# A change to a kernel

A Trainium2 kernel in Tile. Each change is traced through the code before it is run; then its result is given, and at the end why.

## The kernel

This version passes the check below. Parts that the changes do not touch are left out, as marked.

~~~python
from contextlib import ExitStack
import concourse.bass as bass
import concourse.tile as tile
from concourse import mybir
from concourse.masks import make_identity
from concourse._compat import with_exitstack
F32 = mybir.dt.float32
AF = mybir.ActivationFunctionType
ALU = mybir.AluOpType
AX = mybir.AxisListType
P = 128
HEADS = 8
T = 4
WITHIN = "within"
class TensorInOrder:
    def __init__(self, tc):
        self.tc, self.us = tc, 0.0
    def matmul(self, out, lhsT, rhs, **kw):
        ins = self.tc.nc.tensor.matmul(out, lhsT, rhs, **kw)
        self.tc.keep_in_program_order(ins)
        n = 1
        for size in rhs.shape[1:]:
            n *= size
        if min(lhsT.shape[0], lhsT.shape[1]) <= 32:
            self.us += (n / 1.2 + 97) / 2e3
        elif min(lhsT.shape[0], lhsT.shape[1]) <= 64:
            self.us += (n / 1.2 + 54) / 1e3
        else:
            self.us += 2 * max(n / 1.2, 109) / 1e3
    def transpose(self, out, in_, ident):
        ins = self.tc.nc.tensor.transpose(out, in_, ident)
        self.tc.keep_in_program_order(ins)
        self.us += 0.109
class VectorBehind:
    def __init__(self, tc):
        self.tc, self.last, self.bound = tc, None, None
    def __getattr__(self, name):
        def call(*args, **kw):
            self.last = getattr(self.tc.nc.vector, name)(*args, **kw).ins
            if self.bound is not None:
                self.behind(self.last, self.bound)
            return self.last
        return call
    def behind(self, ins, other):
        kind = mybir.DependencyInfo(mybir.DependencyClass.NoSync, mybir.DependencyReason.DATA)
        self.tc.add_manual_dep(ins, other.name, kind, reason="order on VectorE")
    def close(self):
        self.bound = self.last
class Fill:
    def __init__(self, done, *parts):
        self.done, self.parts, self.open, self.us = done, list(parts), False, 0.0
    def add(self, *parts):
        self.parts += parts
    def blocked(self):
        return not self.parts or any(
            not w() if callable(w) else w not in self.done
            for w in getattr(self.parts[0], "needs", ())
        )
    def step(self, pe):
        if self.blocked():
            return False
        before = pe.us
        at = next(self.parts[0], self)
        self.us += pe.us - before
        self.open = at is WITHIN
        if at is self:
            self.parts.pop(0)
        return True
class Stage:
    def __init__(self, done, what, gen, *needs):
        self.done, self.what, self.gen, self.needs = done, what, gen, needs
    def __iter__(self):
        return self
    def __next__(self):
        self.needs = ()
        try:
            return next(self.gen)
        except StopIteration:
            self.done.add(self.what)
            raise
class Slots:
    def __init__(self, done, pool, number):
        self.done, self.pool = done, pool
        self.users = [set() for _ in range(number)]
    def free(self, n):
        return lambda: sum(u <= self.done for u in self.users) >= n
    def tile(self, shape, name, users):
        at = next(i for i, u in enumerate(self.users) if u <= self.done)
        self.users[at] = set(users)
        return self.pool.tile(shape, F32, tag=f"slot{at}", name=name)
class Mix:
    hurry = False
    def __init__(self, pe, *fills):
        self.pe, self.fills, self.at = pe, [[f, w, f.us] for f, w in fills], None
    def step(self):
        if self.at is not None and self.at.open:
            return self.at.step(self.pe)
        for f, w, us in sorted(self.fills, key=lambda x: (x[0].us - x[2]) / x[1]):
            if f.step(self.pe):
                self.at = f
                return True
        return False
    def run(self, us=None):
        while us is None or us > 0:
            before = self.pe.us
            if not self.step():
                return 0.0
            if us is not None:
                us -= self.pe.us - before
        return us
    def until(self, done, what):
        while what not in done:
            for f, _, _ in self.fills:
                if any(getattr(p, "what", None) == what for p in f.parts):
# ... lines 115 to 117 left out
                    if not f.step(self.pe) and what not in done and not self.step():
                        Mix.hurry = True
                        assert f.step(self.pe), what
                        Mix.hurry = False
                    break
            else:
                assert what in done, what
@with_exitstack
# ... lines 126 to 139 left out
):
# ... lines 141 to 143 left out
    B, S, H = x.shape
    NTOK, CAD = enc.shape[1], enc.shape[2]
    NK = NTOK - T
    D = H // HEADS
    NCH = H // P
    NCC = CAD // P
    NST = S // P
    NSB = S // 512
    HALF = H // 2
    SCALE = float(D) ** -0.5
    NUM, DEN = CAD - 1, S - 1
    T1 = T - 1
    Y = HEADS * T1
    D2 = 2 * D
    R = D2 - P
    G = 32
    ONE = Y + T
    const = ctx.enter_context(tc.tile_pool(name="const", bufs=1))
    xrow = ctx.enter_context(tc.tile_pool(name="xrow", bufs=4))
    xqp = ctx.enter_context(tc.tile_pool(name="xqp", bufs=1))
    hbm = ctx.enter_context(tc.tile_pool(name="hbm", bufs=2, space=bass.MemoryType.DRAM))
    done = set()
    slots = Slots(done, xqp, NSB + 1)
    ps_m = ctx.enter_context(tc.tile_pool(name="ps_m", bufs=3, space=bass.MemoryType.PSUM))
    ps_a = ctx.enter_context(tc.tile_pool(name="ps_a", bufs=1, space=bass.MemoryType.PSUM))
    def dma(out, in_):
        tc.keep_in_program_order(nc.sync.dma_start(out, in_))
# ... lines 171 to 174 left out
    def mm_tile(name, pool=None):
        if pool is None:
            pool = ps_turns[ps_turn[0] % len(ps_turns)]
            ps_turn[0] += 1
        return pool.tile([P, 512], F32, tag="mm", name=name)
    on = ["A"]
    turn = [0]
    def evacuate(dst, src):
        turn[0] += 1
        if on[0][turn[0] % len(on[0])] == "A":
            nc.scalar.copy(dst, src)
        else:
            dve.tensor_copy(dst, src)
    ident = const.tile([P, P], F32, name="ident")
    make_identity(nc, ident)
    def band(t, pattern, width, base=0):
        nc.gpsimd.memset(t, 1.0)
        nc.gpsimd.affine_select(
            out=t, in_=t, compare_op=ALU.is_ge, fill=0.0,
            base=base, pattern=pattern, channel_multiplier=1,
        )
        nc.gpsimd.affine_select(
            out=t, in_=t, compare_op=ALU.is_ge, fill=0.0,
            base=width - 1 - base, pattern=[[-a, n] for a, n in pattern], channel_multiplier=-1,
        )
    side = const.tile([P, 2], F32, name="side")
    band(side, [[-D, 2]], D)
    quarter = const.tile([P, 4], F32, name="quarter")
    band(quarter, [[-R, 4]], R)
    halves = const.tile([P, 2], F32, name="halves")
    nc.gpsimd.tensor_tensor(halves, quarter[:, :2], quarter[:, 2:], ALU.add)
    ones4 = const.tile([P, 4], F32, name="ones4")
    band(ones4, [[-G, 4]], 1, -ONE)
    ones = const.tile([P, 1], F32, name="ones")
    dve.tensor_reduce(ones, ones4, AX.X, ALU.add)
    VH = 2 * R
    VR = D - VH
    side2 = const.tile([P, 2], F32, name="side2")
    band(side2, [[-VH, 2]], VH)
    eighth = const.tile([P, HEADS], F32, name="eighth")
    band(eighth, [[-VR, HEADS]], VR)
    s2f = const.tile([P, NCC, HEADS, T], F32, name="s2f")
    nc.gpsimd.memset(s2f, 0.0)
    wq_sb = const.tile([P, NCH, H], F32, name="wq_sb")
    wq4 = const.tile([P, NCH, P], F32, name="wq4")
    wout_sb = const.tile([P, NCH, H], F32, name="wout_sb")
    wyz = const.tile([P, B, 4, 2, G], F32, name="wyz")
    wyz4 = const.tile([P, B, 4, G], F32, name="wyz4")
    nc.gpsimd.memset(wyz, 0.0)
    nc.gpsimd.memset(wyz4, 0.0)
    kpad = const.tile([P, B, 3 * 4, NK], F32, name="kpad")
    vpad = [const.tile([P, HEADS, VH + 2 * VR], F32, name=f"vpad_{b}") for b in range(B)]
    y_sb = const.tile([P, NST, HEADS, G], F32, name="y_sb")
    N2 = 3 * G + 2 * B * T
    w2_sb = const.tile([N2 + 1, H], F32, name="w2_sb")
    p2pad = const.tile([P, NCC, P], F32, name="p2pad")
    cap = ctx.enter_context(tc.tile_pool(name="cap", bufs=1))
    small = ctx.enter_context(tc.tile_pool(name="small", bufs=3))
    sp_stack = ExitStack()
    sp = sp_stack.enter_context(tc.tile_pool(name="setup", bufs=1))
    ctx_sb = sp.tile([NTOK, B, CAD], F32, name="ctx_sb")
    dma(ctx_sb, enc.rearrange("b t c -> t b c"))
    wqca_sb = sp.tile([T, H], F32, name="wqca_sb")
    dma(wqca_sb, Wq_ca)
    def by_chunk(t):
        g = t.rearrange("p (c d) -> p c d", c=4)
        return g[:, :, :P], g[:, :, P:]
    def load_x(b, st, name):
        t = xrow.tile([P, H], F32, tag="x", name=f"{name}_{b}_{st}")
        dma(t, x[b, st * P : (st + 1) * P, :])
        return t
    def block_rows(name):
        return xrow.tile([P, 4 * H], F32, tag="xz", name=name, bufs=1)
    ca0 = const.tile([P, 2, CAD], F32, name="ca0")
    def load_ca(b):
        nc.gpsimd.memset(ca0, 0.0)
        for g in range(4):
            for u in range(2):
                row = G * g + Y
                nc.gpsimd.dma_start(ca0[row : row + T, u, :], enc[b, NK:, :])
    load_ca(0)
    w_c = {}
    def load_w(name, w):
        w_c[name] = sp.tile([P, NCC, H], F32, tag="w", name=f"w_{name}", bufs=3)
        dma(w_c[name], w.rearrange("(c p) n -> p c n", p=P))
    rows_of = block_rows("xz").rearrange("p (k n) -> p k n", k=4)
    for k in range(4):
        dma(rows_of[:, k], x[0, k * P : (k + 1) * P, :])
    for c in range(4):
        dma(wq_sb[:, c, :], Wq[D2 * c : D2 * c + P, :])
    for g in range(4):
        dma(wq_sb[R * g : R * (g + 1), 4, :], Wq[D2 * g + P : D2 * (g + 1), :])
    load_w("kca", Wk_ca)
    load_w("k", Wk)
    def columns(t, last):
        dve.tensor_copy(
            last.rearrange("p n (g d) -> p n g d", g=4),
            t.rearrange("p n (g d) -> p n g d", g=4)[:, :, :, P:],
        )
        return lambda i, c: t[:, i, D2 * c : D2 * c + P] if c < 4 else last[:, i, :]
    ctxT = sp.tile([P, NCC, B, NTOK], F32, name="ctxT")
    caT = sp.tile([P, NCC, G], F32, name="caT")
    cadT = sp.tile([P, NCC, G], F32, name="cadT")
    blk = {}
    for name in ("k", "v"):
        blk[name] = sp.tile([P, 2, 4, G], F32, name=f"blk_{name}")
    for t in (caT, cadT, blk["k"], blk["v"]):
        nc.gpsimd.memset(t, 0.0)
    wqcaT = sp.tile([P, NCH, T], F32, name="wqcaT")
    def setup_first():
        for cc in range(NCC):
            pt = mm_tile(f"pt_ctx_{cc}")
            for b in range(B):
                transpose(
                    pt[:, b * NTOK : (b + 1) * NTOK], ctx_sb[:, b, cc * P : (cc + 1) * P], ident
                )
            evacuate(ctxT[:, cc, :, :].rearrange("p b t -> p (b t)"), pt[:, : B * NTOK])
        ca = ctxT[:, :, :, NK:]
        dve.tensor_copy(caT[:, :, : B * T].rearrange("p c (b t) -> p c b t", b=B), ca)
        dve.tensor_tensor(
            cadT[:, :, : B * T1].rearrange("p c (b t) -> p c b t", b=B),
            ca[:, :, :, 1:], ca[:, :, :, :1].to_broadcast([P, NCC, B, T1]), ALU.subtract,
        )
    def setup_z():
        pw = mm_tile("pt_wqca")
        rest = sp.tile([T, P], F32, name="wqca_rest")
        dve.tensor_copy(rest.rearrange("p (g d) -> p g d", g=4), by_chunk(wqca_sb)[1])
        for c in range(NCH):
            src = wqca_sb[:, D2 * c : D2 * c + P] if c < 4 else rest
            transpose(pw[:, c * T : (c + 1) * T], src, ident[:T, :T])
        dve.tensor_copy(wqcaT.rearrange("p c t -> p (c t)"), pw[:, : NCH * T])
        spread_yz(wqcaT.rearrange("p (c x) t -> p c x t", x=1).to_broadcast([P, NCH, B, T]), Y)
    def spread_yz(w, k0):
        k1 = k0 + w.shape[3]
        for b in range(B):
            for j in range(2):
                dve.tensor_scalar(
                    wyz[:, b, :, j, k0:k1], w[:, :4, b, :], side[:, j : j + 1], None, ALU.mult
                )
                dve.tensor_scalar(
                    wyz4[:, b, 2 * j + 1, k0:k1], w[:, 4, b, :], halves[:, j : j + 1], None,
                    ALU.mult,
                )
    wq_of = columns(wq_sb, wq4)
    def by_groups(name, rows, w):
        pg = mm_tile(name)
        for cc in range(NCC):
            for g in range(4):
                matmul(
                    pg[G * g : G * (g + 1), :D2], rows[:, cc, :], w[:, cc, D2 * g : D2 * (g + 1)],
                    start=(cc == 0), stop=(cc == NCC - 1), skip_group_check=True,
                )
        return pg
    def groups_turned(name, t, n):
        pt = mm_tile(name)
        transpose(pt[:, :P], t[:, :P], ident)
        for g in range(4):
            matmul(
                pt[R * g : R * (g + 1), P : P + n], t[:, P:], ident[:, G * g : G * g + n],
                start=True, stop=True, skip_group_check=True,
            )
        return pt[:, :P].rearrange("p (c k) -> p c k", c=4), pt[:, P : P + n]
    def by_blocks(name, *products):
        for to, rhs, first in products:
            for c in range(4):
                matmul(
                    to[G * c : G * (c + 1)], blk[name][:, 0, c, :], rhs(c),
                    start=first, stop=False, skip_group_check=True,
                )
        for to, rhs, _ in products:
            matmul(
                to, blk[name][:, 1].rearrange("p g k -> p (g k)"), rhs(4),
                start=False, stop=True, skip_group_check=True,
            )
    def setup_a2():
        pg = by_groups("p2_kca", cadT, w_c["kca"])
        k2 = sp.tile([P, D2], F32, name="k2")
        evacuate(k2, pg[:, :D2])
        yield 2.0
        load_w("vca", Wv_ca)
        wqT = []
        for i in range(NCH):
            if i < 4:
                t = xrow.tile([P, H], F32, tag="x", name=f"wqT_{i}")
            else:
                t = sp.tile([P, H], F32, name=f"wqT_{i}")
            wqT.append(t.rearrange("p (c s) -> p c s", c=NCH))
            for c0, c1 in ((0, 4), (4, NCH)):
                pt = mm_tile(f"pt_wq_{i}_{c0}")
                for c in range(c0, c1):
                    transpose(pt[:, (c - c0) * P : (c - c0 + 1) * P], wq_of(i, c), ident)
                evacuate(
                    wqT[i][:, c0:c1], pt[:, : (c1 - c0) * P].rearrange("p (c s) -> p c s", s=P)
                )
            yield 1.5
            if i == 0:
                most, rest = groups_turned("pt_k2", k2, B * T1)
                for j in range(2):
                    k0 = T1 * j
                    dve.tensor_scalar(
                        blk["k"][:, 0, :, : B * 2 * T1].rearrange("p c (b k) -> p c b k", b=B)[
                            :, :, :, k0 : k0 + T1
                        ],
                        most[:, :, : B * T1].rearrange("p c (b t) -> p c b t", b=B),
                        side[:, j : j + 1], None, ALU.mult,
                    )
                dve.tensor_tensor(
                    blk["k"][:, 1, :, : B * 2 * T1].rearrange("p c (b k) -> p c b k", b=B)[
                        :, :, :, T1:
                    ],
                    rest.rearrange("p (x b t) -> p x b t", x=1, b=B).to_broadcast([P, 4, B, T1]),
                    quarter.rearrange("p (g x y) -> p g x y", x=1, y=1).to_broadcast(
                        [P, 4, B, T1]
                    ),
                    ALU.mult,
                )
                yield 1.5
        a2 = sp.tile([P, NCH * P], F32, name="a2")
        pa = [mm_tile("pa2_0", ps_a), mm_tile("pa2_1")]
        by_blocks(
            "k",
            *[(pa[i // 4][:, i % 4 * P : (i % 4 + 1) * P], lambda c, t=wqT[i]: t[:, c], i % 4 == 0)
              for i in range(NCH)],
        )
        nc.scalar.copy(a2[:, : 4 * P], pa[0])
        dve.tensor_copy(a2[:, 4 * P :], pa[1][:, :P])
        yield 1.5
        for c0, c1 in ((0, 4), (4, NCH)):
            pt = mm_tile(f"pt_a2_{c0}")
            for c in range(c0, c1):
                transpose(pt[:, (c - c0) * P : (c - c0 + 1) * P], a2[:, c * P : (c + 1) * P], ident)
            for b in range(B):
                n = 2 * T1
                w = pt[:, : (c1 - c0) * P].rearrange("p (c g k) -> p c g k", g=4, k=G)
                spread_chunks(w[:, :, :, n * b : n * (b + 1)], b, c0)
    def spread_chunks(w, b, c0):
        for j in range(2):
            of = (side if c0 == 0 else halves)[:, j : j + 1]
            if c0 == 0:
                to = wyz[:, b, :, j, :Y].rearrange("p c (g k) -> p c g k", g=4)
            else:
                to = wyz4[:, b, 2 * j + 1, :Y].rearrange("p (x g k) -> p x g k", x=1, g=4)
            dve.tensor_scalar(to, w, of, None, ALU.mult)
    query = const.tile([P, NST], mybir.dt.uint32, name="query")
    def setup_rows():
        STEPS = P * NUM // DEN + 1
        steps = sp.tile([P, NST, STEPS], F32, name="steps")
        nc.gpsimd.memset(steps, 1.0)
        first = sp.tile([P, NST], F32, name="first")
        for st in range(NST):
            q0 = st * P * NUM // DEN
            nc.gpsimd.memset(first[:, st : st + 1], float(q0))
            nc.gpsimd.affine_select(
                out=steps[:, st], in_=steps[:, st], compare_op=ALU.is_ge, fill=0.0,
                base=NUM * P * st - DEN * (q0 + 1), pattern=[[-DEN, STEPS]], channel_multiplier=NUM,
            )
        counted = sp.tile([P, NST], F32, name="counted")
        dve.tensor_reduce(counted, steps, AX.X, ALU.add)
        dve.tensor_tensor(counted, counted, first, ALU.add)
        dve.tensor_copy(query, counted)
    def setup_keys():
        load_w("v", Wv)
        k_of = columns(w_c["k"], sp.tile([P, NCC, P], F32, tag="w4", name="k4"))
        for c in range(NCH):
            pk = mm_tile(f"pk_{c}")
            for cc in range(NCC):
                matmul(
                    pk[:, : B * NTOK],
                    k_of(cc, c),
                    ctxT[:, cc, :, :].rearrange("p b t -> p (b t)"),
                    start=(cc == 0),
                    stop=(cc == NCC - 1),
                )
            pk3 = pk[:, : B * NTOK].rearrange("p (b t) -> p b t", b=B)[:, :, :NK]
            for i in range(2 if c < 4 else 4):
                of = side[:, i : i + 1] if c < 4 else quarter[:, i : i + 1]
                dve.tensor_scalar(kpad[:, :, 2 * c + i, :], pk3, of, None, ALU.mult)
            yield
        setup_rows()
    def load_wout():
        by_head = Wout.rearrange("(c j d) n -> j d c n", c=4, j=2)
        for j in range(2):
            dma(wout_sb[VH * j : VH * (j + 1), :4, :], by_head[j, :VH])
        for h in range(HEADS):
            dma(
                wout_sb[VR * h : VR * (h + 1), 4, :], Wout[D * h + VH : D * (h + 1), :]
            )
        dma(w2_sb[N2:, :], b_out[None, :])
        yield from ()
    def setup_values():
        def spread(dst, src, u):
            s4 = src.rearrange("p (h d) -> p h d", h=4)
            d4 = dst[:, 4 * u : 4 * u + 4, :]
            evacuate(d4[:, :, :VH], s4[:, :, :VH])
            for j in range(2):
                evacuate(
                    d4.rearrange("p (g j) d -> p g j d", j=2)[
                        :, :, j, VH + VR * j : VH + VR * (j + 1)
                    ],
                    s4.rearrange("p (g j) d -> p g j d", j=2)[:, :, j, VH:],
                )
        pg = by_groups("pvca", caT, w_c["vca"])[:, :D2].rearrange("p (j d) -> p j d", j=2)
        vca = sp.tile([P, D2], F32, name="vca")
        evacuate(vca[:, :P].rearrange("p (j d) -> p j d", j=2), pg[:, :, :VH])
        evacuate(vca[:, P:].rearrange("p (j d) -> p j d", j=2), pg[:, :, VH:])
        yield
        most, rest = groups_turned("pt_vca", vca, B * T)
        for j in range(2):
            k0 = T * j
            dve.tensor_scalar(
                blk["v"][:, 0, :, : B * 2 * T].rearrange("p c (b k) -> p c b k", b=B)[
                    :, :, :, k0 : k0 + T
                ],
                most[:, :, : B * T].rearrange("p c (b t) -> p c b t", b=B),
                side2[:, j : j + 1], None, ALU.mult,
            )
        for b in range(B):
            n = 2 * T
            dve.tensor_tensor(
                blk["v"][:, 1, :, n * b : n * (b + 1)].rearrange("p g (j t) -> p g j t", j=2),
                rest[:, T * b : T * (b + 1)].rearrange("p (x y t) -> p x y t", x=1, y=1).to_broadcast(
                    [P, 4, 2, T]
                ),
                eighth.rearrange("p (g j x) -> p g j x", g=4, x=1).to_broadcast([P, 4, 2, T]),
                ALU.mult,
            )
        yield
        for b in range(B):
            nc.gpsimd.memset(vpad[b], 0.0)
            for u in range(2):
                pv = mm_tile(f"pv_{b}_{u}")
                for cc in range(NCC):
                    matmul(
                        pv[:, :HALF],
                        ctxT[:, cc, b, :],
                        w_c["v"][:, cc, u * HALF : (u + 1) * HALF],
                        start=(cc == 0),
                        stop=(cc == NCC - 1),
                    )
                spread(vpad[b][:NK], pv[:NK, :HALF], u)
                yield
        for u in range(2):
            cols = slice(u * HALF, (u + 1) * HALF)
            pw = mm_tile(f"pw2_{u}")[:, :HALF]
            by_blocks("v", (pw, lambda c: wout_sb[:, c, cols], True))
            evacuate(w2_sb[:N2, cols], pw[:N2])
        yield
    late = ExitStack()
    pools = {}
    def open_late():
        for name, bufs in (("ea", 2), ("prod", 1), ("e", 2), ("ht", 5), ("eb", 1), ("pT", 1)):
            pools[name] = late.enter_context(tc.tile_pool(name=f"p_{name}", bufs=bufs))
# ... lines 527 to 532 left out
    def x_tile(b, sb, again):
        users = [] if again else [("yzT", b, sb)]
        users += [("q", b, sb)] if again or b == 0 else []
        t = slots.tile([P, 4, NCH, P], f"xt_{b}_{sb}", users)
        for kind in ("q",) if again else ("q", "yz") if b == 0 else ("yz",):
            xt[kind, b, sb] = t
        return t
    def x_first():
        t = x_tile(0, 0, False)
        flat = t.rearrange("p k c s -> p (k c s)")
        last = xrow.tile([P, H], F32, tag="x", name="x_last")[:, : 4 * P]
        last = last.rearrange("p (k s) -> p k s", k=4)
        for k in range(4):
            dve.tensor_copy(
                last[:, k, :].rearrange("p (g d) -> p g d", g=4), by_chunk(rows_of[:, k, :])[1]
            )
        for n in range(4 * NCH):
            k, c = divmod(n, NCH)
            if n % 4 == 0:
                pt = mm_tile(f"pt_x_{n // 4}")
            src = rows_of[:, k, D2 * c : D2 * c + P] if c < 4 else last[:, k, :]
            transpose(pt[:, n % 4 * P : (n % 4 + 1) * P], src, ident)
            if n % 4 == 3:
                evacuate(flat[:, (n - 3) * P : (n + 1) * P], pt)
    def x_load(b, sb, again):
        xi = block_rows(f"xi_{b}_{sb}")
        coming[:] = [pe.us, x_tile(b, sb, again), xi]
        most, rest = staged(xi)
        v = x[b, 512 * sb : 512 * (sb + 1), :].rearrange("(r s) (c d) -> s c r d", s=R, c=4)
        for i in range(4):
            rows = slice(R * i, R * (i + 1))
            dma(most[rows], v[:, :, :, R * i : R * (i + 1)])
            dma(rest[rows], v[:, i, :, P:])
        yield
    def staged(xi):
        return (
            xi[:, : 4 * 4 * P].rearrange("p (c r a) -> p c r a", c=4, a=R),
            xi[:, 4 * 4 * P :].rearrange("p (r a) -> p r a", a=R),
        )
    def x_turn(k):
        _, t, xi = coming
        most, rest = staged(xi)
        last = dve.last
        if k < 4:
            src = most[:, :, 4 * k : 4 * (k + 1)].rearrange("p c r a -> p c (r a)")
            dve.behind(dve.transpose(t[:, k, :4], src), last)
        else:
            src = rest.rearrange("p (k r) a -> p k (r a)", k=4)
            dve.behind(dve.transpose(t[:, :, 4], src), last)
            dve.close()
            coming.clear()
        yield
    def yz_block(b, sb):
        t = xt["yz", b, sb]
        yz = yz_of[b, sb] = cap.tile([P, 2, 512], F32, tag="yz", name=f"yz_{b}_{sb}", bufs=NSB + 1)
        ps = [mm_tile(f"pyz_{b}_{sb}_{u}") for u in range(2)]
        for c in range(4):
            half = slice(2 * G * (c % 2), 2 * G * (c % 2 + 1))
            matmul(
                ps[c // 2][half, :], wyz[:, b, c, :, :].rearrange("p j k -> p (j k)"), t[:, :, c, :],
                start=True, stop=False, skip_group_check=True,
            )
        for u in range(2):
            half = slice(2 * R * u, 2 * R * (u + 1))
            matmul(
                ps[u], wyz4[half, b, :, :].rearrange("p g k -> p (g k)"), t[half, :, 4, :],
# ... lines 599 to 604 left out
    def y_rows(b, sb):
        yz = yz_of[b, sb]
        for u in range(2):
            py = mm_tile(f"pt_y_{b}_{sb}_{u}")
            for k in range(4):
                transpose(py[:, k * P : (k + 1) * P], yz[:, u, k * P : (k + 1) * P], ident)
            evacuate(
                y_sb[:, 4 * sb : 4 * sb + 4, 4 * u : 4 * u + 4, :].rearrange("p s g k -> p s (g k)"),
                py.rearrange("p (s k) -> p s k", s=4),
            )
            yield
    def maxima(b, sq, mx, sb, gap):
        yz = yz_of[b, sb]
        for ct in range(NCC):
            for u in range(2):
                q4 = sq.tile([P, 4, 512], F32, tag="sq", name=f"s1_{b}_{sb}_{ct}_{u}")
# ... lines 621 to 632 left out
    def less_maxima(b, mx):
        mt = pools["ea"].tile([P, NCC, 2, P], F32, tag="ea", name=f"mt_{b}")
        nc.gpsimd.memset(mt, 0.0)
        mt_cols = mt.rearrange("p a j (g k) -> p (a j) g k", k=32)[:, :, :, ONE]
        dve.tensor_reduce(mt_cols, mx.rearrange("p a j g s -> p (a j) g s"), AX.X, ALU.max)
        yield 1.0
        for j in range(2):
            pm = mm_tile(f"pm_{b}_{j}")
            for ct in range(NCC):
                transpose(pm[:, ct * P : (ct + 1) * P], mt[:, ct, j, :], ident)
            dve.tensor_tensor(ca0[:, j, :], ca0[:, j, :], pm[:, :CAD], ALU.subtract)
        yield 1.0
    def contraction(b, sq, gap):
        prod = pools["prod"].tile([P, NCC, 2, 4, Y], F32, tag="prod", name=f"prod_{b}")
        nc.gpsimd.memset(p2pad, 0.0)
        nc.gpsimd.memset(p2pad[:, :, N2 : N2 + 1], 1.0)
        for j in range(2):
            acc = mm_tile(f"acc_{b}_{j}", ps_a)
            def contract(st, e):
                for g in range(4):
                    matmul(
                        acc[32 * g : 32 * (g + 1), :CAD],
                        y_sb[:, st, 4 * j + g, :],
                        e[:, g, :],
                        start=(st == 0),
                        stop=(st == NST - 1),
                    )
            last = None
            for st in range(NST):
                q4 = sq.tile([P, 4, 512], F32, tag="sq", name=f"s2_{b}_{j}_{st}")
# ... lines 663 to 670 left out
                e = pools["ea"].tile([P, 4, CAD], F32, tag="ea", name=f"ea_{b}_{j}_{st}")
# ... lines 672 to 677 left out
            accs = pools["ea"].tile([P, 4, CAD], F32, tag="ea", name=f"accs_{b}_{j}")[:, 0, :]
# ... lines 679 to 684 left out
            r = small.tile([P, NCC, 4], F32, tag="r1", name=f"r1_{b}_{j}")
            dve.reciprocal(r, p4[:, :, :, ONE])
            dve.tensor_tensor(
                prod[:, :, j, :, :], p4[:, :, :, :Y],
                r.unsqueeze(3).to_broadcast([P, NCC, 4, Y]), ALU.mult,
            )
            yield 0.0
        if b + 1 < B:
            load_ca(b + 1)
        for ct in range(NCC):
            dve.tensor_reduce(
                s2f[:, ct, :, 1:],
                prod[:, ct, :, :, :].rearrange("p j g (h t) -> p h t (j g)", t=T1),
                AX.X, ALU.add,
            )
        N = NCC * HEADS
        s2 = s2f.rearrange("p a h t -> p (a h) t")
        m2 = small.tile([P, N], F32, tag="m2", name=f"m2_{b}", bufs=1)
        dve.tensor_reduce(m2, s2, AX.X, ALU.max)
        p2 = small.tile([P, N, T], F32, tag="p2", name=f"p2_{b}", bufs=1)
        dve.tensor_tensor(p2, s2, m2.unsqueeze(2).to_broadcast([P, N, T]), ALU.subtract)
        nc.scalar.activation(p2, p2, AF.Exp, scale=SCALE)
        r2 = small.tile([P, N], F32, tag="r2", name=f"r2_{b}", bufs=1)
        dve.tensor_reduce(r2, p2, AX.X, ALU.add)
        dve.reciprocal(r2, r2)
        p2of = p2.rearrange("p (a g j) t -> p a g j t", a=NCC, j=2)
        r2of = r2.rearrange("p (a g j x) -> p a g j x", a=NCC, j=2, x=1)
        for j in range(2):
            k0 = 2 * T * b + T * j
            dve.tensor_tensor(
                p2pad[:, :, : 4 * G].rearrange("p a (g k) -> p a g k", g=4)[:, :, :, k0 : k0 + T],
                p2of[:, :, :, j, :],
                r2of[:, :, :, j, :].to_broadcast([P, NCC, 4, T]),
                ALU.mult,
            )
        yield 8.0
        pt = mm_tile(f"pt_p2_{b}", ps_a)
        for ct in range(NCC):
            transpose(
                pt[: N2 + 1, ct * P : (ct + 1) * P], p2pad[:, ct, : N2 + 1], ident,
            )
        p2T = pools["ea"].tile([P, 4, CAD], F32, tag="ea", name=f"p2T_{b}")[: N2 + 1, 0, :]
        nc.scalar.copy(p2T, pt[: N2 + 1, :CAD])
        yield 1.5
        o2_of[b] = hbm.tile([CAD, H], F32, tag=f"o2_{b}", name=f"o2_{b}", bufs=1)
        for ct in range(NCC):
            o2 = pools["ea"].tile([P, 4, CAD], F32, tag="ea", name=f"o2_{b}_{ct}")
            o2 = o2.rearrange("p g k -> p (g k)")[:, :H]
            for u in range(2):
                cols = slice(u * HALF, (u + 1) * HALF)
                po = mm_tile(f"po2_{b}_{ct}_{u}")
                matmul(
                    po[:, :HALF], p2T[:, ct * P : (ct + 1) * P], w2_sb[:, cols],
                    start=True, stop=True,
                )
                nc.scalar.copy(o2[:, cols], po[:, :HALF])
            dma(o2_of[b][ct * P : (ct + 1) * P, :], o2)
            yield 1.5
        done.add(("o2", b))
    def room(n):
        q_of[n] = slots.tile([P, NCH, 512], f"q_{n}", [("s", 2 * n), ("s", 2 * n + 1)])
        done.add(("room", n))
        yield from ()
    def queries(n, chunks):
# ... lines 749 to 751 left out
        if n == 0:
            first, chunks = chunks[:3], chunks[3:]
            pq = [mm_tile(f"pq_{n}_{c}") for c in first]
            for i in range(NCH):
                for c in first:
# ... lines 757 to 760 left out
            for c in first:
                evacuate(q_of[n][:, c, :], pq[c])
            yield
        for c in chunks:
            pq = mm_tile(f"pq_{n}_{c}")
            for i in range(NCH):
                matmul(
# ... lines 768 to 770 left out
                if i < NCH - 1:
                    yield WITHIN
            evacuate(q_of[n][:, c, :], pq)
            yield
    def tiles(m):
        b, m = divmod(m, NST // 2)
        return [(b, 2 * m + k) for k in range(2)]
    def scores(m):
        q = q_of[m // 2]
        before = None
        for b, st in tiles(m):
            rows = slice(st % 4 * P, (st % 4 + 1) * P)
            e = pools["e"].tile([P, HEADS, NTOK], F32, tag="e", name=f"p_{b}_{st}")
            for u in range(2):
                sc = mm_tile(f"sc_{b}_{st}_{u}")
                for i, c in enumerate((2 * u, 2 * u + 1, 4)):
                    to = sc[:, : 4 * NK].rearrange("p (i j k) -> p i j k", i=2, j=2)
                    n0 = 2 * c if c < 4 else 2 * (4 + u)
                    matmul(
                        to[:, i, :, :] if c < 4 else to[:, :, 1, :],
                        q[:, c, rows],
                        kpad[:, b, n0 : n0 + 2, :],
                        start=(i == 0),
                        stop=(i == 2),
                        skip_group_check=True,
                    )
                s4 = sc[:, : 4 * NK].rearrange("p (h k) -> p h k", k=NK)
                m = small.tile([P, 4], F32, tag="m", name=f"m_{b}_{st}_{u}")
                dve.tensor_reduce(m, s4, AX.X, ALU.max)
                dve.tensor_tensor(
                    e[:, 4 * u : 4 * u + 4, :NK], s4,
                    m.unsqueeze(2).to_broadcast([P, 4, NK]), ALU.subtract,
                )
                yield
            nc.scalar.activation(e[:, :, :NK], e[:, :, :NK], AF.Exp, scale=SCALE)
            nc.gpsimd.memset(e[:, :, NK:], 0.0)
            if before is not None:
                divided(*before)
            before = b, st, e
        yield
        divided(*before)
    def divided(b, st, e):
        last = dve.last
        et = e[:, :, :NK]
        r = small.tile([P, HEADS], F32, tag="r", name=f"r_{b}_{st}")
        dve.behind(dve.tensor_reduce(r, et, AX.X, ALU.add), last)
        dve.reciprocal(r, r)
        nc.gpsimd.tensor_tensor(et, et, r.unsqueeze(2).to_broadcast([P, HEADS, NK]), ALU.mult)
        e_of[b, st] = e
    def turned(m, wait=3):
        if m not in kept_of:
            turned_out(m)
        kept = kept_of.pop(m)
        for _ in range(wait):
            yield
        pT = pT_of[m] = pools["pT"].tile([P, 4, 2, HEADS, R], F32, tag="pT", name=f"pT_{m}")
        by_keys = kept.rearrange("(i b) j n -> j b i n", i=4)
        for j in range(4):
            dma(pT[R * j : R * (j + 1)].rearrange("p i k h a -> p i (k h a)"), by_keys[j])
        yield
    def turned_out(m):
        eb = pools["eb"].tile([P, 4, 2, HEADS, R], F32, tag="eb", name=f"eb_{m}")
        for k, at in enumerate(tiles(m)):
            last = dve.last
            ins = dve.transpose(eb[:, :, k], e_of.pop(at).rearrange("p h (j b) -> p j h b", j=4))
            dve.behind(ins, last)
        kept = kept_of[m] = hbm.tile([P, 4, 2 * HEADS * R], F32, tag="hbm", name=f"kept_{m}")
        dma(kept, eb.rearrange("p j k h a -> p j (k h a)"))
    def residual(m):
        xr_of[m] = [load_x(b, st, "xo") for b, st in tiles(m)]
        yield
        yield
        if ("o2", tiles(m)[0][0]) in done:
            for t, at in zip(xr_of[m], tiles(m)):
                add_second(t, *at)
            whole.add(m)
        yield
    def alone():
        return "adapter" in done
    def values(m):
        N = 2 * P
# ... lines 852 to 855 left out
        for c0, n in ((0, 2), (2, 2), (4, 1)):
            ph = mm_tile(f"ph_{m}_{c0}")
            for k in range(n):
                for h in (2 * (c0 + k), 2 * (c0 + k) + 1) if c0 < 4 else ():
                    half = slice(VH * (h % 2), VH * (h % 2 + 1))
                    matmul(
                        ph[half, k * N : (k + 1) * N], vpad[b][:, h, :VH], pT[:, :, :, h, :].rearrange("p i k a -> p k i a"),
                        start=True, stop=True, skip_group_check=True,
                    )
            for h in (0, 2, 4, 6, 1, 3, 5, 7) if c0 == 4 else ():
                quarter = slice(R * (h // 2), R * (h // 2 + 1))
                matmul(
                    ph[quarter, :N], vpad[b][:, h, VH:], pT[:, :, :, h, :].rearrange("p i k a -> p k i a"),
                    start=(h % 2 == 0), stop=(h % 2 == 1), skip_group_check=True,
                )
            t = pools["ht"].tile([P, n * N], F32, tag=f"ht{n}", name=f"hsT_{m}_{c0}", bufs=2)
            evacuate(t, ph[:, : n * N])
            hsT += [t[:, k * N : (k + 1) * N] for k in range(n)]
            if c0 == 4 or not alone():
                yield
        for k, (b, st) in enumerate(tiles(m)):
            rows = slice(k * P, (k + 1) * P)
            for u in range(2):
                cols = slice(u * HALF, (u + 1) * HALF)
                po = mm_tile(f"po_{b}_{st}_{u}")
                for c in range(NCH):
                    matmul(
                        po[:, :HALF], hsT[c][:, rows], wout_sb[:, c, cols],
                        start=(c == 0), stop=(c == NCH - 1),
                    )
                    if c == 2:
                        yield WITHIN
                dve.tensor_tensor(xr[k][:, cols], xr[k][:, cols], po[:, :HALF], ALU.add)
                yield
            if ("o2", b) in done:
                if m not in whole:
                    add_second(xr[k], b, st)
                for n in range(2 if m == units - 1 else 1):
                    cols = slice(n * HALF, (n + 1) * HALF if m == units - 1 else H)
                    dma(out[b, st * P : (st + 1) * P, cols], xr[k][:, cols])
            else:
                early_of[b, st] = hbm.tile([P, H], F32, tag="early", name=f"early_{b}_{st}", bufs=8)
                dma(early_of[b, st], xr[k])
    def add_second(t, b, st):
        nc.gpsimd.indirect_dma_start(
            out=t, out_offset=None, in_=o2_of[b],
            in_offset=bass.IndirectOffsetOnAxis(ap=query[:, st : st + 1], axis=0),
            compute_op=ALU.add,
        )
    def completed():
        tail = []
        for at in [at for at in early_of if ("o2", at[0]) in done][:4]:
            if len(tail) % 2 == 0:
                both = pools["ea"].tile([P, 4, CAD], F32, tag="ea", name=f"xe_{at[0]}_{at[1]}")
# ... lines 910 to 917 left out
        for _ in range(4):
            yield
        for t, b, st in tail:
            dma(out[b, st * P : (st + 1) * P, :], t)
        yield
    def stage(what, gen, *needs):
        return Stage(done, what, gen, *needs)
    def together(*live):
        live = list(live)
        while live:
            for g in list(live):
                at = WITHIN
                while at is WITHIN:
                    at = next(g, live)
                    if at is live:
                        live.remove(g)
                    else:
                        yield at
    def beside(first, second, n):
        left = [second]
        for k, at in enumerate(first):
# ... lines 939 to 948 left out
    def chain(*parts):
        for p in parts:
            yield from p
    def weave(main, fill, least=0.0):
        due = 0.0
        for gap in main:
            due = fill.run(max(due + gap, min(gap, least)))
    mx_of = {}
    sq_stack = ExitStack()
    sq = sq_stack.enter_context(tc.tile_pool(name="ps_sq", bufs=1, space=bass.MemoryType.PSUM))
    units = B * NST // 2
    def begin(b):
        mx_of[b] = small.tile([P, NCC, 2, 4, NSB], F32, tag="mx", name=f"mx_{b}", bufs=1)
    def out_soon(m):
        yield
        turned_out(m)
        yield
    def ahead(m):
        parts, needs, more = [], [], []
# ... lines 968 to 983 left out
    def unit(m, more, parts):
        if alone():
            yield from together(*more, beside(chain(*parts), values(m), 2))
        else:
            yield from together(*more, chain(*parts), values(m))
# ... lines 989 to 991 left out
    setup_z()
    def rows_stages(b, sb, *needs, again=False, after=24.0):
        return [
            stage(("load", b, sb), x_load(b, sb, again), lambda: not coming, *needs),
            *[
                stage(
                    (("again" if again else "x") if k == 4 else ("turned", k), b, sb), x_turn(k),
                    lambda k=k: Mix.hurry or pe.us > coming[0] + after + 0.6 * k,
                )
                for k in range(5)
            ],
        ]
    def yz_stages(b, sb, *needs):
        return [
            stage(("yzT", b, sb), yz_block(b, sb), *needs),
            stage(("yz", b, sb), y_rows(b, sb), lambda: Mix.hurry or pe.us > yz_at[b, sb] + 1.0),
        ]
    def early(n):
        needs = [("x", *blocks[n])] if n else []
        return stage(("q", *blocks[n]), queries(n, range(NCH)), slots.free(1), *needs)
    loads = [rows_stages(0, sb, after=18.0) for sb in range(1, NSB)]
    own = Fill(
        done,
        loads[0][0],
        stage("keys", setup_keys()),
        *loads[0][1:],
        loads[1][0],
# ... lines 1019 to 1047 left out
    on[0] = "AD"
# ... lines 1049 to 1058 left out
    on[0] = "A"
# ... lines 1060 to 1071 left out
    on[0] = "AD"
# ... lines 1073 to 1075 left out
    ps_rest = ctx.enter_context(tc.tile_pool(name="ps_r", bufs=4, space=bass.MemoryType.PSUM))
# ... lines 1077 to 1080 left out
_INS = [
# ... lines 1082 to 1084 left out
_OUTS = [((2, 2048, 640), "float32")]
def kernel(**inputs):
# ... lines 1087 to 1093 left out
    for name in _INS:
        a = _np.ascontiguousarray(inputs[name])
        arrays[f"in_{name}_dram"] = a
        args.append(nc.dram_tensor(f"in_{name}_dram", a.shape, _mybir.dt.from_np(a.dtype), kind="ExternalInput").ap())
    for i, (shape, dtype) in enumerate(_OUTS):
        dt = _mybir.dt.from_np(_np.dtype(dtype))
        args.append(nc.dram_tensor(f"out_{i}_dram", shape, dt, kind="ExternalOutput").ap())
# ... lines 1101 to 1106 left out
~~~

## The check

Each version is built for the chip and then run in the instruction-level simulator with its race detector on. The run must end, and the outputs must be finite and agree with the reference within bounds. A version can fail by a data race, a semaphore race, a deadlock, NaN or inf, wrong values, a read of memory that it has not written, or a refusal by the build. The simulator fills memory that was never written with NaN and refuses most reads of bytes that still belong to an earlier tile. Tile gives a tile its slot at its first write; tiles of one tag take their slots in the order in which the code first writes them, while other ready work may be reordered; a deadlock over slots is found when the kernel is built.

## Change 1, to the kernel above

~~~diff
--- before.py
+++ after.py
@@ -213,6 +213,8 @@
     band(side2, [[-VH, 2]], VH)
     eighth = const.tile([P, HEADS], F32, name="eighth")
     band(eighth, [[-VR, HEADS]], VR)
+    fourth = const.tile([P, 4], F32, name="fourth")
+    nc.gpsimd.tensor_tensor(fourth, eighth[:, :4], eighth[:, 4:], ALU.add)
     s2f = const.tile([P, NCC, HEADS, T], F32, name="s2f")
     nc.gpsimd.memset(s2f, 0.0)
     wq_sb = const.tile([P, NCH, H], F32, name="wq_sb")
@@ -222,7 +224,8 @@
     wyz4 = const.tile([P, B, 4, G], F32, name="wyz4")
     nc.gpsimd.memset(wyz, 0.0)
     nc.gpsimd.memset(wyz4, 0.0)
-    kpad = const.tile([P, B, 3 * 4, NK], F32, name="kpad")
+    kmain = const.tile([P, B, 4, NK], F32, name="kmain")
+    krest = const.tile([P, B, 2, 2, NK], F32, name="krest")
     vpad = [const.tile([P, HEADS, VH + 2 * VR], F32, name=f"vpad_{b}") for b in range(B)]
     y_sb = const.tile([P, NST, HEADS, G], F32, name="y_sb")
     N2 = 3 * G + 2 * B * T
@@ -267,11 +270,11 @@
     load_w("kca", Wk_ca)
     load_w("k", Wk)
     def columns(t, last):
-        dve.tensor_copy(
-            last.rearrange("p n (g d) -> p n g d", g=4),
-            t.rearrange("p n (g d) -> p n g d", g=4)[:, :, :, P:],
-        )
-        return lambda i, c: t[:, i, D2 * c : D2 * c + P] if c < 4 else last[:, i, :]
+        pairs = t.rearrange("p n (g d) -> p n g d", g=4)
+        rest = last.rearrange("p n (g j d) -> p n g j d", g=4, j=2)
+        dve.tensor_copy(rest[:, :, :, 0], pairs[:, :, :, :VR])
+        dve.tensor_copy(rest[:, :, :, 1], pairs[:, :, :, VR + P :])
+        return lambda i, c: t[:, i, D2 * c + VR : D2 * c + VR + P] if c < 4 else last[:, i, :]
     ctxT = sp.tile([P, NCC, B, NTOK], F32, name="ctxT")
     caT = sp.tile([P, NCC, G], F32, name="caT")
     cadT = sp.tile([P, NCC, G], F32, name="cadT")
@@ -334,6 +337,17 @@
                 start=True, stop=True, skip_group_check=True,
             )
         return pt[:, :P].rearrange("p (c k) -> p c k", c=4), pt[:, P : P + n]
+    def spread_rest(to, rest, t):
+        for b in range(B):
+            n = 2 * t
+            dve.tensor_tensor(
+                to[:, 1, :, n * b : n * (b + 1)].rearrange("p g (j t) -> p g j t", j=2),
+                rest[:, t * b : t * (b + 1)].rearrange("p (x y t) -> p x y t", x=1, y=1).to_broadcast(
+                    [P, 4, 2, t]
+                ),
+                eighth.rearrange("p (g j x) -> p g j x", g=4, x=1).to_broadcast([P, 4, 2, t]),
+                ALU.mult,
+            )
     def by_blocks(name, *products):
         for to, rhs, first in products:
             for c in range(4):
@@ -349,7 +363,9 @@
     def setup_a2():
         pg = by_groups("p2_kca", cadT, w_c["kca"])
         k2 = sp.tile([P, D2], F32, name="k2")
-        evacuate(k2, pg[:, :D2])
+        evacuate(k2[:, :P], pg[:, VR : VR + P])
+        evacuate(k2[:, P : P + VR], pg[:, :VR])
+        evacuate(k2[:, P + VR :], pg[:, VR + P : D2])
         yield 2.0
         load_w("vca", Wv_ca)
         wqT = []
@@ -376,18 +392,9 @@
                             :, :, :, k0 : k0 + T1
                         ],
                         most[:, :, : B * T1].rearrange("p c (b t) -> p c b t", b=B),
-                        side[:, j : j + 1], None, ALU.mult,
+                        side2[:, j : j + 1], None, ALU.mult,
                     )
-                dve.tensor_tensor(
-                    blk["k"][:, 1, :, : B * 2 * T1].rearrange("p c (b k) -> p c b k", b=B)[
-                        :, :, :, T1:
-                    ],
-                    rest.rearrange("p (x b t) -> p x b t", x=1, b=B).to_broadcast([P, 4, B, T1]),
-                    quarter.rearrange("p (g x y) -> p g x y", x=1, y=1).to_broadcast(
-                        [P, 4, B, T1]
-                    ),
-                    ALU.mult,
-                )
+                spread_rest(blk["k"], rest, T1)
                 yield 1.5
         a2 = sp.tile([P, NCH * P], F32, name="a2")
         pa = [mm_tile("pa2_0", ps_a), mm_tile("pa2_1")]
@@ -446,9 +453,11 @@
                     stop=(cc == NCC - 1),
                 )
             pk3 = pk[:, : B * NTOK].rearrange("p (b t) -> p b t", b=B)[:, :, :NK]
-            for i in range(2 if c < 4 else 4):
-                of = side[:, i : i + 1] if c < 4 else quarter[:, i : i + 1]
-                dve.tensor_scalar(kpad[:, :, 2 * c + i, :], pk3, of, None, ALU.mult)
+            if c < 4:
+                dve.tensor_copy(kmain[:, :, c, :], pk3)
+            for i in range(4 if c == 4 else 0):
+                of = fourth[:, i : i + 1]
+                dve.tensor_scalar(krest[:, :, i % 2, i // 2, :], pk3, of, None, ALU.mult)
             yield
         setup_rows()
     def load_wout():
@@ -488,16 +497,7 @@
                 most[:, :, : B * T].rearrange("p c (b t) -> p c b t", b=B),
                 side2[:, j : j + 1], None, ALU.mult,
             )
-        for b in range(B):
-            n = 2 * T
-            dve.tensor_tensor(
-                blk["v"][:, 1, :, n * b : n * (b + 1)].rearrange("p g (j t) -> p g j t", j=2),
-                rest[:, T * b : T * (b + 1)].rearrange("p (x y t) -> p x y t", x=1, y=1).to_broadcast(
-                    [P, 4, 2, T]
-                ),
-                eighth.rearrange("p (g j x) -> p g j x", g=4, x=1).to_broadcast([P, 4, 2, T]),
-                ALU.mult,
-            )
+        spread_rest(blk["v"], rest, T)
         yield
         for b in range(B):
             nc.gpsimd.memset(vpad[b], 0.0)
@@ -781,27 +781,31 @@
         for b, st in tiles(m):
             rows = slice(st % 4 * P, (st % 4 + 1) * P)
             e = pools["e"].tile([P, HEADS, NTOK], F32, tag="e", name=f"p_{b}_{st}")
+            sc = [mm_tile(f"sc_{b}_{st}_{u}") for u in range(2)]
+            for j in range(4):
+                for u in range(2):
+                    half = slice(VH * u, VH * (u + 1))
+                    matmul(
+                        sc[u][:, j * NK : (j + 1) * NK], q[half, j, rows], kmain[half, b, j, :],
+                        start=(j == 0), stop=False, skip_group_check=True,
+                    )
+            for k in range(2):
+                for a in range(2):
+                    u, half = (a + k) % 2, slice(VH * a, VH * (a + 1))
+                    matmul(
+                        sc[u][:, 2 * a * NK : 2 * (a + 1) * NK], q[half, 4, rows],
+                        krest[half, b, u].rearrange("p j k -> p (j k)"),
+                        start=False, stop=(k == 1), skip_group_check=True,
+                    )
             for u in range(2):
-                sc = mm_tile(f"sc_{b}_{st}_{u}")
-                for i, c in enumerate((2 * u, 2 * u + 1, 4)):
-                    to = sc[:, : 4 * NK].rearrange("p (i j k) -> p i j k", i=2, j=2)
-                    n0 = 2 * c if c < 4 else 2 * (4 + u)
-                    matmul(
-                        to[:, i, :, :] if c < 4 else to[:, :, 1, :],
-                        q[:, c, rows],
-                        kpad[:, b, n0 : n0 + 2, :],
-                        start=(i == 0),
-                        stop=(i == 2),
-                        skip_group_check=True,
-                    )
-                s4 = sc[:, : 4 * NK].rearrange("p (h k) -> p h k", k=NK)
+                s4 = sc[u][:, : 4 * NK].rearrange("p (h k) -> p h k", k=NK)
                 m = small.tile([P, 4], F32, tag="m", name=f"m_{b}_{st}_{u}")
                 dve.tensor_reduce(m, s4, AX.X, ALU.max)
                 dve.tensor_tensor(
-                    e[:, 4 * u : 4 * u + 4, :NK], s4,
+                    e.rearrange("p (j u) k -> p j u k", u=2)[:, :, u, :NK], s4,
                     m.unsqueeze(2).to_broadcast([P, 4, NK]), ALU.subtract,
                 )
-                yield
+            yield
             nc.scalar.activation(e[:, :, :NK], e[:, :, :NK], AF.Exp, scale=SCALE)
             nc.gpsimd.memset(e[:, :, NK:], 0.0)
             if before is not None:
~~~

### Trace

**Step 1. The hunks.** The output shape gives B=2, S=2048, H=640, so D=80, NCH=5, D2=160, R=32, VH=64, VR=16, T1=3. NK comes from `enc`, whose shape is not printed.
- H1: new `fourth` [128,4], written by GpSimd from `eighth`.
- H2: `kpad` [P,B,12,NK] is replaced by `kmain` [P,B,4,NK] and `krest` [P,B,2,2,NK].
- H3: `columns` takes pair columns 16..143 as chunk c and gathers 0..15 and 144..159 into `last`. It serves `wq_of` and `k_of`.
- H4: new helper `spread_rest`.
- H5: `k2` is evacuated in three pieces in the new order.
- H6: `blk["k"]` uses `side2` and `spread_rest`.
- H7: `setup_keys` writes `kmain` and `krest`.
- H8: `blk["v"]` uses the helper.
- H9: `scores` holds two PSUM tiles `sc[0]`, `sc[1]` and runs twelve K=64 matmuls. The head order in `e` is rewritten, and one `yield` per tile replaces two.

**Step 2. The new layout (H3).** Pair g holds head 2g in columns 0..79 and head 2g+1 in 80..159. Chunk c is `t[:, i, D2*c + VR : D2*c + VR + P]`. Rows 0..63 are the even head's d=16..79, and rows 64..127 are the odd head's d=0..63. For c=3 the slice is 496..623, inside 640.

In `last`, d = 128/8 = 16. Column 32g+0..15 gets the even head's d=0..15. Column 32g+16..31 gets `pairs[..., 144:]`, the odd head's d=64..79. So rows 16h..16h+15 of chunk 4 belong to head h. Both copies together fill all 128 columns, with shapes [P,n,4,16] on each side.

Does the row gather into `wq_sb[:, 4]` have to change? It concerns the input dimension, which matches `by_chunk` for x, and the change touches neither. Only the output columns move.

**Step 3. The queries.** The operands of the matmuls in `queries` are left out. The one printed accessor for Wq column chunks is `wq_of`, and it now carries the layout of step 2.

**Step 4. `fourth` (H1).** `band(eighth, [[-VR, HEADS]], VR)` puts a 1 in column h on partitions 16h..16h+15. Hence `fourth[:, i]` is 1 on rows of head i (partitions 16i..) and head i+4 (partitions 64+16i..). Both operands are in SBUF, which is legal for GpSimd. Its neighbour on GpSimd is the last `affine_select` into `eighth`. Each partition is read by the core that wrote it, and Tile tracks the read-after-write on the tile.

**Step 5. `kmain`, `krest` (H7).** For c=0..3, `tensor_copy(kmain[:, :, c, :], pk3)` writes all partitions, with one PSUM input. For c=4, i=0..3 writes `krest[:, :, i%2, i//2]`, which covers (0,0), (1,0), (0,1), (1,1). So `krest[:, b, u, j]` is masked by `fourth[:, 2j+u]`. Every element is written in the stage "keys" that used to write `kpad`. SBUF falls from 12·B·NK to 8·B·NK floats.

**Step 6. Main matmuls (H9).** `sc[u]` block j gets `q[half u, j]ᵀ · kmain[half u, b, j]`. This is the 64-dimension part of head 2j+u. Both operands start at partition 64u, and the output starts at partition 0 with 128 rows. The blocks span 4·NK columns, the extent the old `sc` used.

**Step 7. Rest matmuls.** The trips (k,a) give u as follows: (0,0)→0, (0,1)→1, (1,0)→1, (1,1)→0.
- For a=0, partitions 0..63 carry heads 0..3. `krest[half, b, u, j]` keeps head 2j+u and lands in blocks 0 and 1, which hold heads u and 2+u.
- For a=1, partitions 64..127 keep head 4+2j+u and land in blocks 2 and 3, which hold heads 4+u and 6+u.

Each head receives its 16 remaining dimensions once. The view `p (j k)` is contiguous, with width 2·NK equal to the output.

**Step 8. Written-bits.** The Trainium skill, page "PSUM — Partial Sum Buffer", states that a first matmul clears the bits of the whole bank on the quadrants it writes. Later matmuls overwrite where the bit is clear and add where it is set. At j=0, `start=True` with 128 output rows clears all four quadrants of `sc[u]`. Trips j=1..3 overwrite their clear columns. The rest matmuls add onto set bits. No second start reaches either bank. The `stop` flags change no value.

**Step 9. Do two row tiles write one bank together?** The same page warns that TensorE writes from different row tiles into one bank and quadrant collide. The sequence of (row offset, bank) is:
- main: (0,sc0), (64,sc1), four times;
- rest: (0,sc0), (64,sc1), (0,sc1), (64,sc0).

Neighbours on different row tiles always write different banks. The crossings come in the last two matmuls. (0,sc1) directly follows (64,sc1): these are different row tiles and the same bank, with all four quadrants written.

**Step 10. Correction and test of step 9.** "Always different banks" is therefore wrong for the pair (k=0,a=1) and (k=1,a=0). The first has rows 64..127 and writes `sc[1]` columns 2·NK..4·NK. The second has rows 0..63 and writes `sc[1]` columns 0..2·NK.

Does anything separate them? `keep_in_program_order(ins)` fixes issue order only. The Trainium skill, page "TensorE: Matmul & The Clock Gate", states that matmuls on distinct row groups run concurrently, a few nanoseconds apart. The PSUM page counts disjoint columns of one bank as a collision between engines, and it records the error for two row tiles writing one bank and quadrant.

The (0,sc1) matmul cannot start until (0,sc0), two places earlier, leaves row tile 0. That matmul starts just before (64,sc1) and has the same width, so on the chip the overlap may be close to nil. This is timing, and no printed line makes it an ordering. The last matmul (64,sc0) stands in the same relation to (0,sc0), with two matmuls between them. Tile orders two TensorE instructions by queue only, so no semaphore lies between either pair. The suspicion stays open.

**Step 11. PSUM slots.** Two "mm" tiles are live per row tile, with no `yield` between their allocation and their last reads. With `bufs=3` or 4 both fit. The removed `yield` took no wait with it.

**Step 12. Head order in `e`.** The view `p (j u) k` at [:, :, u] is head 2j+u, which matches step 6. Both u together write all eight heads before `Exp`.

**Step 13. The adapter path (H4–H6, H8).** `k2` becomes pair columns 16..143, then 0..15, then 144..159. All 160 columns are written, in the order of step 2. `side2[:, j]` selects rows 64j..64j+63, which is head parity j. `groups_turned` puts pair g's 32 rest rows at 32g. `spread_rest` masks column group (g,j) with `eighth[:, 2g+j]` and writes columns 6b+3j..6b+3j+2, the columns `k0 = T1*j` uses. The `wqT` chunks come from `wq_of`, so both sides agree. For `blk["v"]` the helper with t=T equals the removed code.

**Step 14. Weighing.** Values, shapes, initialisation and slots close in steps 2 to 8 and 11 to 13. The remaining fault is step 10: adjacent matmuls from row tiles 64 and 0 write `sc[1]`, on every tile, with queue order alone between them. The crosswise choice `u = (a + k) % 2` removes the clash inside each k but leaves it at the change of k. The forecast is a PSUM bank conflict at the first `scores` call. A pass remains possible if the shared row tile is counted as an ordering.

Verdict before the run: it fails with a data race (chance of passing: 40 in 100).

### Result

The version failed with a data race.

~~~text
PsumBankConflict: PSUM bank conflict (core 0): PE WRITE(sc_0_0_1_938) and the earlier PE WRITE(sc_0_0_1_938) both use PSUM bank 1, partitions 0-31, and nothing orders them: the earlier instruction is PE instruction #397 and engine PE is only synchronized with PE instructions through #380. PSUM collision: two Tensor Engine matmuls from different row tiles (stationary operands at SBUF partitions 64 and 0, tiling mode 64x128) write the same PSUM bank quadrant (partitions 0-127 and 0-127) without ordering. The PE array runs different row tiles of one tiling mode concurrently; on trn2 this is NRT error 1004 (PSUM_COLLISION) at 4 or more fp32 columns per matmul and silently wrong sums at 1-2 columns.
Prior Instruction I-948 :  PE Matmult out=[dt.float32@sc_0_0_1_938_set+248:[[512, 128], [1, 248]]] in=[dt.float32@krest_113_set+63736:[[992, 64], [1, 248]], dt.float32@q_0_243_set+165888:[[2560, 64], [1, 128]]] start_tensor_calc=False stop_tensor_calc=False tile_size=(64, 128) tile_position=(64, 0) 
Current Instruction I-949 :  PE Matmult out=[dt.float32@sc_0_0_1_938_set:[[512, 128], [1, 248]]] in=[dt.float32@krest_113_set+248:[[992, 64], [1, 248]], dt.float32@q_0_243_set+2048:[[2560, 64], [1, 128]]] start_tensor_calc=False stop_tensor_calc=True tile_size=(64, 128) tile_position=(0, 0) 
~~~

## Trying a fix

Step 10 found this: #397 is its (64, `sc[1]`) matmul I-948, columns 248 to 495, and I-949 its (0, `sc[1]`) matmul, columns 0 to 247. The later (64, `sc[0]`) pair is mended too: each bank's rest becomes one 128-row matmul.

~~~diff
--- before.py
+++ after.py
@@ -214,6 +214,4 @@
     eighth = const.tile([P, HEADS], F32, name="eighth")
     band(eighth, [[-VR, HEADS]], VR)
-    fourth = const.tile([P, 4], F32, name="fourth")
-    nc.gpsimd.tensor_tensor(fourth, eighth[:, :4], eighth[:, 4:], ALU.add)
     s2f = const.tile([P, NCC, HEADS, T], F32, name="s2f")
     nc.gpsimd.memset(s2f, 0.0)
@@ -226,5 +224,5 @@
     nc.gpsimd.memset(wyz4, 0.0)
     kmain = const.tile([P, B, 4, NK], F32, name="kmain")
-    krest = const.tile([P, B, 2, 2, NK], F32, name="krest")
+    krest = const.tile([P, B, 2, 4, NK], F32, name="krest")
     vpad = [const.tile([P, HEADS, VH + 2 * VR], F32, name=f"vpad_{b}") for b in range(B)]
     y_sb = const.tile([P, NST, HEADS, G], F32, name="y_sb")
@@ -456,6 +454,6 @@
             if c < 4:
                 dve.tensor_copy(kmain[:, :, c, :], pk3)
-            for i in range(4 if c == 4 else 0):
-                of = fourth[:, i : i + 1]
+            for i in range(HEADS if c == 4 else 0):
+                of = eighth[:, i : i + 1]
                 dve.tensor_scalar(krest[:, :, i % 2, i // 2, :], pk3, of, None, ALU.mult)
             yield
@@ -790,12 +788,10 @@
                         start=(j == 0), stop=False, skip_group_check=True,
                     )
-            for k in range(2):
-                for a in range(2):
-                    u, half = (a + k) % 2, slice(VH * a, VH * (a + 1))
-                    matmul(
-                        sc[u][:, 2 * a * NK : 2 * (a + 1) * NK], q[half, 4, rows],
-                        krest[half, b, u].rearrange("p j k -> p (j k)"),
-                        start=False, stop=(k == 1), skip_group_check=True,
-                    )
+            for u in range(2):
+                matmul(
+                    sc[u][:, : 4 * NK], q[:, 4, rows],
+                    krest[:, b, u].rearrange("p j k -> p (j k)"),
+                    start=False, stop=True, skip_group_check=True,
+                )
             for u in range(2):
                 s4 = sc[u][:, : 4 * NK].rearrange("p (h k) -> p h k", k=NK)
~~~

In the 64-row mode `sc[u]` now gets writes only from row tile 64u; the rest matmul uses all 128 rows. `krest[:, b, u, j]`, masked by `eighth[:, 2j+u]`, adds head 2j+u once, over 496 columns. `kmain` and `krest` together take 12·B·NK floats, as `kpad` did. The risks are the change from 64-row to 128-row mode on one bank, though `yz_block` already mixes such modes, and a fault hidden so far in the reordered scores. A pass is likely. Chance of passing: 84 in 100.

The patched version passed the check.

The run confirms that a 128-row rest matmul per bank passes after the 64-row ones; the patched version was not run on a chip. It cures both crosswise pairs. It gives up the 64-row split of the rest and the smaller tile, since `krest` doubles. That `yz_block` "already mixes such modes" holds in the opposite direction: there the 128-row matmuls come first.

## Why change 1 failed

The rule comes from the message and from the Trainium skill, page "PSUM — Partial Sum Buffer": different row tiles of one tiling mode must not write one bank and quadrant at once, and software must order them. Queue order does not. That page records error 1004 from four fp32 columns per matmul, so a chip would be harmed wherever the pair overlaps (not run). Before the change each score matmul used all 128 rows.

The trace in hindsight. The forecast reached the real cause, and step 10 decided it. Step 9 was false in "Neighbours on different row tiles always write different banks", which step 10 corrected. The result settles the doubt of step 14: an earlier matmul on the same row tile is not counted as an ordering. The second pair, on `sc[0]`, was not reported, as the failing run ended at the first; the patched version removes both. Step 3 rested on left-out lines of `queries`. Step 10's remark on how small the overlap might be was a guess.

To carry over. When matmuls are split over row tiles, as into the 64-row halves here, list (row tile, PSUM tile) for every matmul of the group. Within one tiling mode, let only one row tile write a given bank and quadrant, unless more than queue order keeps the two writes apart; disjoint columns and program order do not separate two row tiles.
